# A change to a kernel

A Trainium2 kernel in raw Bass. Each change is traced through the code before it is run; then its result is given, and at the end why.

## The inputs

From the reference program:

~~~python
kernel_name = 'mk_seq_postln_d1_jaxref_r4_0ffbc5'
_drawn_inputs = setup_inputs
def setup_inputs(seed: int=0):
    np.random.seed(seed)
    _w = jnp.asarray
    def _L0_attn_setup():
        import math
        import jax, jax.numpy as jnp
        import numpy as np
        NUM_HEAD = 16
        EMB = 512
        HEAD_DIM = EMB // NUM_HEAD
        B, T = (2, 512)
        def get_slopes(n):
            start = 2 ** (-2 ** (-(math.log2(n) - 3)))
            return np.array([start * start ** i for i in range(n)], dtype=np.float32)
        key = jax.random.key(seed)
        ks = jax.random.split(key, 5)
        x = jax.random.normal(ks[0], (B, T, EMB), jnp.float32)
        def w(k, scale=0.02):
            return jax.random.normal(k, (EMB, EMB), jnp.float32) * scale
        return {'x': x, 'Wq': w(ks[1]), 'bq': jnp.zeros((EMB,), jnp.float32), 'Wk': w(ks[2]), 'bk': jnp.zeros((EMB,), jnp.float32), 'Wv': w(ks[3]), 'bv': jnp.zeros((EMB,), jnp.float32), 'Wo': w(ks[4], scale=0.02 / math.sqrt(24)), 'bo': jnp.zeros((EMB,), jnp.float32)}
    _L0_attn_in = _L0_attn_setup()
    def _L0_ffn_setup():
        import jax, jax.numpy as jnp
        import numpy as np
        D_MODEL = 512
        D_FF = 2048
        N_EXPERTS = 4
        B, S = (2, 512)
        key = jax.random.key(seed)
        ks = jax.random.split(key, 6)
        scale = 0.02
        return {'hidden_states': jax.random.normal(ks[0], (B, S, D_MODEL), dtype=jnp.float32), 'Wr': jax.random.normal(ks[1], (D_MODEL, N_EXPERTS), dtype=jnp.float32) * scale, 'br': jnp.zeros((N_EXPERTS,), dtype=jnp.float32), 'Wg': jax.random.normal(ks[2], (N_EXPERTS, D_MODEL, D_FF), dtype=jnp.float32) * scale, 'Wu': jax.random.normal(ks[3], (N_EXPERTS, D_MODEL, D_FF), dtype=jnp.float32) * scale, 'Wd': jax.random.normal(ks[4], (N_EXPERTS, D_FF, D_MODEL), dtype=jnp.float32) * scale}
    _L0_ffn_in = _L0_ffn_setup()
    _d = {'L0_attn_x': _L0_attn_in['x'], 'L0_attn_Wq': _L0_attn_in['Wq'], 'L0_attn_bq': _L0_attn_in['bq'], 'L0_attn_Wk': _L0_attn_in['Wk'], 'L0_attn_bk': _L0_attn_in['bk'], 'L0_attn_Wv': _L0_attn_in['Wv'], 'L0_attn_bv': _L0_attn_in['bv'], 'L0_attn_Wo': _L0_attn_in['Wo'], 'L0_attn_bo': _L0_attn_in['bo'], 'L0_ffn_Wr': _L0_ffn_in['Wr'], 'L0_ffn_br': _L0_ffn_in['br'], 'L0_ffn_Wg': _L0_ffn_in['Wg'], 'L0_ffn_Wu': _L0_ffn_in['Wu'], 'L0_ffn_Wd': _L0_ffn_in['Wd']}
    _x0 = _d['L0_attn_x']
    _d['L0_attn_x'] = jax.random.normal(jax.random.fold_in(jax.random.key(seed), 1), (4, 512, 512), dtype=_x0.dtype)
    del _x0
    return _d
def setup_inputs(seed=0):
    import zlib
    import numpy as np
    out = dict(_drawn_inputs(seed))
    spreads = {'L0_attn_bq': (0.0, 0.8),
     'L0_attn_bk': (0.0, 0.8),
     'L0_attn_bv': (0.0, 0.8),
     'L0_attn_bo': (0.0, 0.1),
     'L0_ffn_br': (0.0, 0.394)}
    factors = {'L0_attn_Wq': 8.0, 'L0_attn_Wk': 8.0, 'L0_attn_Wv': 4.601, 'L0_attn_Wo': 3.733}
    for name, (base, spread) in spreads.items():
        noise = np.random.default_rng([zlib.crc32(name.encode()), seed]).standard_normal(out[name].shape)
        drawn = base * np.exp(spread * noise) if base else spread * noise
        out[name] = jnp.asarray(drawn.astype(out[name].dtype))
    for name, factor in factors.items():
        out[name] = (out[name] * factor).astype(out[name].dtype)
    return out
~~~

## The kernel

This version passes the check below. Parts that the changes do not touch are left out, as marked.

~~~python
import math
from collections import deque
from contextlib import ExitStack
import numpy as np
import concourse.bass as bass
from concourse import mybir
F32 = mybir.dt.float32
F32R = mybir.dt.float32r
I32 = mybir.dt.int32
U32 = mybir.dt.uint32
ALU = mybir.AluOpType
ACT = mybir.ActivationFunctionType
AX_X = mybir.AxisListType.X
P = 128
NB, SEQ, D = 4, 512, 512
NH = 16
HD = D // NH
GH = P // HD
KT = D // P
QT = SEQ // P
NG = NB * (NH // GH)
GPB = NH // GH
NT = NB * QT
NE, FF = 4, 2048
NS = NT + NE - 1
SW = NS + NS % 2
NC = FF // P
TRASH = 4096
VW = 2 * HD + 1
EPS = 1e-5
MASKED = -1e30
C_FULL, C_SLOT, C_TOKEN = 0, NT, NT + NS
C_QSCALE = C_TOKEN + NT
C_FIRST = C_QSCALE + KT
C_LANE = C_FIRST + SW + 1
N_SMALL = C_LANE + P
WK, WQ, WV, WO = range(4)
LOW, HIGH = {WQ: 0, WK: 3}, {WQ: 1, WK: 2}
LOW_PARTS = tuple(LOW.values())
STACKED = ((HIGH[WQ], HIGH[WK]), (LOW[WQ], HIGH[WK]), (HIGH[WQ], LOW[WK]))
FIRST = {WK: P, WQ: P, WV: 2 * P, WO: D}
QUERY_TILES = ((3,), (0, 1), (2,))
KEY_TILES = ((2,), (0,), (1, 3))
PER_HEAD = len(QUERY_TILES)
U = NB * NH * PER_HEAD
PER_GROUP = GH * PER_HEAD
T0 = NT - QT
LAST = NB - 1
DONE = (GPB - 1) * GH
AHEAD = 6
NUPS, NDS, NX = 2, 4, 3
LAG, VL = 7, 10
STEPS, WORK = U + VL, U + LAG
# ... lines 54 to 60 stand in the diff
NPAIR = len(PAIRS)
U_BANKS, T_BANKS, D_BANKS = (0, 1, 7), (2, 3), (4, 5, 6)
SPLIT_BY = {0: "K", 1: "Q", 3: "V", 9: "bv_wo"}
EQ, DIFF, EXPD, MAX, POS, TILES, TMP, W, FULL, PAST = range(10)
R_DIFF, R_HOT, R_COUNT, R_PLACE, R_LANE = 3, 6, 11, 27, 28
R_ROWS = R_LANE + QT + 1
R_SLOT = R_ROWS + 3
R_OUT = R_SLOT + 4
def columns(n, part):
    return slice(FIRST[n], D) if part else slice(0, FIRST[n])
def part_of(n, m):
    return 0 if (m + 1) * P <= FIRST[n] else 1
def spans(tiles):
    at = 0
    for i in tiles:
        yield i, at, (i + 1) * P
        at += (i + 1) * P
def key_spans(tiles):
    at = 0
    for j in tiles:
        yield j, at, SEQ - j * P
        at += SEQ - j * P
def is_head_step(u, lag):
    return u >= lag and (u - lag) % PER_HEAD == 0 and (u - lag) // PER_HEAD < NB * NH
def slopes():
    start = 2 ** (-2 ** (-(math.log2(NH) - 3)))
    return [float(np.float32(start * start ** i)) for i in range(NH)]
def cost_of(job):
    kind, t = job[0], job[1]
    return {"xT": [53] * 4, "K": [213] * 12, "Q": [213] * 12, "V": [107] * 24, "bv_wo": [213] * 12,
            "OT": [53] * (3 if t // QT == LAST else 4), "OP": [213] * (9 if t // QT == LAST else 12),
            "x1t": [53] * 4, "logit": [107] * 8, "OT_last": [53] * 4, "OP_rest": [213] * 3}[kind]
class Plan:
    def __init__(self):
        self.number, self.bank, self.before, self.act_number = {}, {}, {}, {}
        self.slices = {(u, half): [] for u in range(WORK) for half in range(2)}
        self.taken_at = {u: [] for u in range(STEPS + 1)}
        self.moments_at = {}
        self.normal_at = {}
        self.flushed = {}
        self.used = {}
    def add(self, job, banks, bank=None):
        n = len(self.number)
        self.number[job] = n + 1
        if bank is None:
            bank = n % banks
        self.bank[job] = bank
        self.before[job] = self.used.get(bank)
        self.used[bank] = job
        if job[0] not in ("bv_wo", "OP", "OP_rest", "logit"):
            self.act_number[job] = len(self.act_number) + 1
def row_jobs(b, n):
# ... lines 113 to 118 stand in the diff
    first = [("xT", 0, k) for k in range(KT)] + [("K", 0), ("Q", 0), ("V", 0, 0), ("V", 0, 1)]
    for n, job in enumerate(first):
# ... lines 121 to 129 stand in the diff
            return [("x", t, job[2])]
        if kind in ("K", "Q", "V"):
            group = t * 2 if kind == "V" else t
            return [("read", "xT", group // GPB, k) for k in range(KT)] + [("split", kind)]
        if kind == "OT":
            return [("o", t // QT * NH + (DONE if t // QT == LAST else NH) - 1), ("begun", "OP", t - 1)]
        return {"OP": [("read", "OT", t)], "x1t": [("ln", t), ("begun", "logit", t - 1)], "logit": [("read", "x1t", t)], "bv_wo": [("split", kind)]}[kind]
    def flush(u):
        nonlocal pending
        for job in pending:
            plan.taken_at[u].append(job)
            plan.flushed[job] = u
            fresh.append(("read",) + job)
            if job[0] == "OP" and job[1] < T0:
# ... lines 144 to 154 stand in the diff
                if prior is not None and plan.flushed.get(prior, STEPS) + (1 - half) > u:
                    return
                queue.remove(now_job)
                ready.add(("begun",) + now_job)
                plan.add(now_job, 2)
                left = list(enumerate(cost_of(now_job)))
            i, cost = left.pop(0)
            got = plan.slices[u, half]
            if got and got[-1][0] == now_job:
                got[-1][2] = i + 1
            else:
                got.append([now_job, i, i + 1])
# ... lines 167 to 186 stand in the diff
            ready.add(("split", SPLIT_BY[u]))
        if later:
            kind, t = later.popleft()
            if kind == "moments":
                plan.moments_at[u] = t
            else:
                plan.normal_at[u] = t
                fresh.append(("ln", t))
        for t in range(2 * QT, NT):
            if plan.flushed.get(("OP", t - 2 * QT), STEPS) + X_LOAD <= u:
                ready.add(("x", t // QT, t % QT))
        if u < WORK:
            g = min(u // PER_GROUP, NG - 1)
            step = u - g * PER_GROUP
            b, m = divmod(g, GPB)
            if step == 0:
                if g == 0:
# ... lines 204 to 214 stand in the diff
            for j in range(QT):
                if next_x and ("x", next_x, j) in ready and ("xT", next_x, j) not in turned:
                    turned.append(("xT", next_x, j))
                    queue.appendleft(turned[-1])
            if m == 0 and g and step == VL:
                queue.append(("V", g // 2 + 1, 0))
# ... lines 221 to 228 stand in the diff
                        queue.remove(j)
                    queue.extendleft(reversed(first + [("K", g + 1), ("Q", g + 1)]))
            if u == U:
                for t in range(T0, NT):
                    if t > T0:
                        queue.append(("OP", t - 1))
                    queue.append(("OT", t))
                queue.append(("OP", NT - 1))
            work(u, 0, budget(u, 0))
        if is_head_step(u, VL + PER_HEAD + 2):
            ready.add(("o", (u - VL - PER_HEAD - 2) // PER_HEAD))
        if u >= U:
            ready.update(fresh)
        if u < WORK:
            work(u, 1, budget(u, 1))
        ready.update(fresh)
        fresh.clear()
# ... lines 246 to 252 stand in the diff
    for job in list(queue):
        plan.add(job, 6)
        plan.after_loop.append(job)
    plan.tail = [("OT_last", 0)] + [("OP_rest", t) for t in range(T0, NT)] + [
        ("x1t", T0), ("x1t", T0 + 1), ("logit", T0), ("x1t", T0 + 2), ("logit", T0 + 1),
        ("x1t", T0 + 3), ("logit", T0 + 2), ("logit", T0 + 3)]
    for job in plan.tail:
        plan.add(job, 6)
    return plan
def build(nc, x, Wq, bq, Wk, bk, Wv, bv, Wo, bo, Wr, br, Wg, Wu, Wd,
          c_ident, c_dist, c_before, c_small, c_qscale, out):
    SLOPE = slopes()
    plan = make_plan()
    x1_dram = nc.dram_tensor("x1_scratch", (NT * P, D), F32, kind="Internal").ap()
    x_rows = x.rearrange("b (t p) d -> b p t d", p=P)
    out_rows = out.rearrange("b t d -> (b t) d")
    with ExitStack() as ctx:
        ctx.enter_context(nc.allow_non_contiguous_dma(reason="small vectors laid across partitions"))
        def semaphore(name):
            return ctx.enter_context(nc.semaphore(name))
        banks = [ctx.enter_context(nc.psum_tensor(f"bank{i}", [P, 512], F32)) for i in range(8)]
        side_banks = banks[6:8] + banks[0:4]
        class Map:
            def __init__(self, at):
                self.at = (at + 31) // 32 * 32
            def put(self, name, shape, dtype):
                t = nc.alloc_sbuf_tensor_at(name, shape, dtype, offset=self.at)
                self.at += (4 * int(np.prod(shape[1:])) + 31) // 32 * 32
                return t
        keep = Map(nc._sbuf_addr_for_side("left"))
        ident = keep.put("ident", [P, P], F32)
        small = keep.put("small", [P, N_SMALL], F32)
        logits = keep.put("logits", [P, NT, NE], F32)
        slot_expert = keep.put("slot_expert", [P, NS], I32)
        row_token = keep.put("row_token", [P, NS], I32)
        out_token = keep.put("out_token", [P, NS], I32)
        row_weight = keep.put("row_weight", [P, NS], F32)
        consts = Map(keep.at)
        route = keep.put("route", [P, 10, NT, NE], F32)
        causal = consts.put("causal", [P, P], F32)
        key_bias = consts.put("key_bias", [P, NH, QT], F32)
        max_row = consts.put("max_row", [QT, 2, P], F32R)
        row_shift = consts.put("row_shift", [P, 1], F32)
        assert consts.at <= keep.at
        hot_pad = keep.put("hot_pad", [P, 2 * NT - 1, NE], F32R)
        hot_order = keep.put("hot_order", [P, NE], F32)
        weight_split = keep.put("weight_split", [P, 2, NT], F32R)
        stats = keep.put("stats", [P, 2, 6], F32)
        mv = keep.put("mv", [P, 2, 2], F32)
        rstd = keep.put("rstd", [P, 2, 2], F32)
        mhalf = keep.put("mhalf", [P, 2], F32)
        y_sum = keep.put("y_sum", [P, NPAIR], F32)
        y_mean = keep.put("y_mean", [P, NPAIR, 2], F32)
        y_mom = keep.put("y_mom", [P, NPAIR, 3], F32)
        y_var = keep.put("y_var", [P, NPAIR, 2], F32)
        y_rstd = keep.put("y_rstd", [P, NPAIR, 2], F32)
        y_shift = keep.put("y_shift", [P, NPAIR], F32)
        top = nc._sbuf_addr_for_side("right") // 32 * 32 - 4 * 2 * QT * D
        x_tok = Map(top).put("x_tok", [P, 2, QT, D], F32)
        raw_at = top + 4 * QT * D
        up_raw = Map(raw_at).put("up_raw", [P, NUPS, KT, 2, P], F32)
        squares = Map(raw_at).put("squares", [P, D], F32)
        p1 = Map(keep.at)
        w_hi = [p1.put(f"w_hi{n}", [P, KT, D], F32R) for n in range(3)]
        w_lo = [p1.put(f"w_lo{n}", [P, KT, D], F32R) for n in range(3)]
        after_kqv = p1.at
        w_hi.append(p1.put("w_hi3", [P, KT, D], F32R))
        w_lo.append(p1.put("w_lo3", [P, KT, D], F32R))
        dist = p1.put("dist", [P, SEQ], F32)
        late = Map(p1.at)
        lane_hot = late.put("lane_hot", [P, NT, P], F32R)
        inside = late.put("inside", [P, NT, SW + 1], F32)
        placed = late.put("placed", [P, NT, 3, SW], F32R)
        tile_counts = late.put("tile_counts", [P, 2, NT // 2 + NT, NE], F32)
        xT_hi = p1.put("xT_hi", [P, KT, SEQ], F32R)
        xT_lo = p1.put("xT_lo", [P, KT, SEQ], F32R)
        qk = p1.put("qk", [P, 4, SEQ], F32R)
        stacks_at = p1.at
        stack = p1.put("stack", [3 * HD + 1, NSTK, 2, SEQ], F32R)
        q_stack, k_stack = stack[:, :, 0, :], stack[:, :, 1, :]
# ... lines 333 to 341 left out
        bias_col = p1.put("bias_col", [P, 3, GPB], F32)
# ... lines 343 to 350 left out
        assert p1.at + 4 * 4 * KT * D <= top
        early = Map(pT_at)
        qscale = early.put("qscale", [P, D], F32)
        before = early.put("before", [P, P], F32)
# ... lines 355 to 360 left out
        x1T_hi = [m.put(f"x1T_hi{n}", [P, KT, P], F32R) for n, m in enumerate((p1, second))]
        x1T_lo = [m.put(f"x1T_lo{n}", [P, KT, P], F32R) for n, m in enumerate((p1, second))]
        assert p1.at <= top, (p1.at, top)
        assert late.at <= stacks_at
# ... lines 365 to 367 left out
        assert p2.at <= after_kqv
# ... lines 369 to 376 left out
        assert p2.at <= raw_at, p2.at
# ... lines 378 to 411 left out
        s_upraw = [semaphore(f"up_raw_loaded{n}") for n in range(NUPS)]
# ... lines 413 to 430 left out
        w_count = {w: n + 1 for n, w in enumerate(W_ORDER)}
        xT_count = {b: max(done("xT", b, k) for k in range(KT)) for b in range(NB)}
        kqv_done = max(done("K", NG - 1), done("Q", NG - 1), done("V", NG // 2 - 1, 1))
# ... lines 434 to 446 left out
        def o_heads(t):
            b = t // QT
            return b * NH + (DONE if b == LAST else NH)
# ... lines 450 to 459 left out
        def sync(sp):
# ... lines 461 to 467 left out
            def load_first_part(h, n, low):
                rows = slice(h * HD, (h + 1) * HD)
                for r, (q_part, k_part) in enumerate(STACKED):
                    part = k_part if n == WK else q_part
                    if (part in LOW_PARTS) == low:
                        sp.dma_start(stack[r * HD:(r + 1) * HD, h, 1 if n == WK else 0, :].bitcast(F32),
                                     qk[rows, part, :].bitcast(F32)).then_inc(s_stack[h], 16)
            def load_first_stack(h, n, job):
                sp.wait_ge(s_side_act, plan.act_number[job])
                load_first_part(h, n, False)
                sp.wait_ge(s_side_dve, plan.number[job])
                load_first_part(h, n, True)
            def load_stacks(hd):
                g, h = divmod(hd, GH)
                sp.wait_ge(s_side_dve, max(done("K", g), done("Q", g)))
                if hd >= NSTK:
                    sp.wait_ge(s_sT, (hd - NSTK + 1) * PER_HEAD)
                for r, (q_part, k_part) in enumerate(STACKED):
                    sp.dma_start(stack[r * HD:(r + 1) * HD, hd % NSTK, :, :].bitcast(F32),
                                 stack_rows(h, q_part, k_part)).then_inc(s_stack[hd % NSTK], 16)
            def load_row(hd):
                sp.wait_ge(s_maxrow, hd + 1)
                sp.dma_start(q_stack[3 * HD:3 * HD + 1, hd % NSTK, :].rearrange("p (i n) -> p i n", i=QT).bitcast(F32),
                             max_row[:, hd % 2, :].bitcast(F32)).then_inc(s_rowin[hd % 2], 16)
            def store_x1(t):
                sp.wait_ge(s_ln, t + 1)
                sp.dma_start(x1_dram[t * P:(t + 1) * P, :], x1_row(t)).then_inc(s_x1[t % NX], 16)
            def load_up(c, e):
                n, idx = (c * NE + e) % NUPS, c * NE + e
                if idx >= NUPS:
                    pc, pe_ = divmod(idx - NUPS, NE)
                    sp.wait_ge(s_uphi, (idx - NUPS + 1) * KT)
                    sp.wait_ge(s_uplo, up_pool_count(pc, pe_))
                    if pc:
                        sp.wait_ge(s_uplo_dve, pc)
                cols = slice(c * P, (c + 1) * P)
                for half, W_ in enumerate((Wg, Wu)):
                    sp.dma_start(up_raw[:, n, :, half, :],
                                 W_[e].rearrange("(k p) f -> p k f", p=P)[:, :, cols]).then_inc(s_upraw[n], 16)
            def load_down(c, e):
                idx = c * NE + e
                if idx >= NDS:
                    sp.wait_ge(s_dhi, idx - NDS + 1)
                    sp.wait_ge(s_dlo, idx - NDS + 1)
                sp.dma_start(down_raw[:, idx % NDS, :],
                             Wd[e, c * P:(c + 1) * P, :]).then_inc(s_downraw[idx % NDS], 16)
            sp.dma_start(ident[:, :], c_ident).then_inc(s_ident, 16)
            for j in range(QT):
                load_x(0, j)
            sp.dma_start(small[:, :], c_small).then_inc(s_const, 16)
            for n, vec in enumerate((bk, bq, bv)):
                sp.dma_start(bias_col[:, n, :], vec.rearrange("(m p) -> p m", p=P)).then_inc(s_const, 16)
            load_weight(WK, 1)
            load_weight(WQ, 1)
            sp.dma_start(dist[:, :], c_dist).then_inc(s_const2, 16)
            sp.dma_start(before[:, :], c_before).then_inc(s_const2, 16)
            sp.dma_start(bo_row[:, :], bo.partition_broadcast(P)).then_inc(s_const2, 16)
            sp.dma_start(br_row[:, :], br.partition_broadcast(P)).then_inc(s_const2, 16)
            sp.dma_start(wr[:, :, :], Wr.rearrange("(k p) e -> p k e", p=P)).then_inc(s_const2, 16)
            load_weight(WV, 1)
            load_weight(WO, 0)
            for j in range(QT):
                load_x(1, j)
            for h in (0, 1):
                load_first_stack(h, WK, ("K", 0))
            for h in (0, 1):
                load_first_stack(h, WQ, ("Q", 0))
            next_stack = GH
            for u in range(STEPS):
                if is_head_step(u, ROW_AT):
                    load_row((u - ROW_AT) // PER_HEAD)
                for _ in range(2):
                    if (next_stack < NB * NH and plan.flushed[("Q", next_stack // GH)] <= u
                            and (next_stack < NSTK or (next_stack - NSTK) * PER_HEAD + PER_HEAD - 1 + LAG < u)):
                        load_stacks(next_stack)
                        next_stack += 1
                for t in [job[1] for job in plan.taken_at[u] if job[0] == "OP" and job[1] < T0]:
                    sp.wait_ge(s_side_dve, done("OP", t))
                    if t + 2 * QT < NT:
                        load_x(t // QT + 2, t % QT)
                    elif t == T0 - 1:
                        for e in range(NUPS):
# ... lines 550 to 558 stand in the diff
            for e in range(NE):
                load_down(0, e)
            for c in range(NC):
                for pr in range(NPAIR):
                    if pr < NE and c + 1 < NC:
                        load_down(c + 1, pr)
                    if c + 1 < NC and pr == 4:
                        for e in range(NUPS):
                            load_up(c + 1, e)
                for e in range(NE - NUPS):
                    if c + 1 < NC:
                        load_up(c + 1, e + NUPS)
        def tensor(pe):
            def products(bank_ap, st_hi, st_lo, mv_hi, mv_lo, tiles, i0, i1):
                steps = [(a, b, k) for k in tiles for a, b in ((st_hi, mv_hi), (st_lo, mv_hi), (st_hi, mv_lo))]
                for i in range(i0, min(i1, len(steps))):
                    a, b, k = steps[i]
                    mm = pe.matmul(bank_ap, a(k), b(k), start=(i == 0), stop=(i == len(steps) - 1))
                return mm
            def side(job, i0, i1):
                kind, t = job[0], job[1]
                bank = side_banks[plan.bank[job]]
                prior = plan.before[job]
                if i0 == 0 and prior is not None:
                    pe.wait_ge(s_side_dve, plan.number[prior])
                if i0 == 0 and prior is None and plan.number[job] > KT:
                    if plan.bank[job] < 4:
                        pe.wait_ge(s_biased, U)
                    else:
                        pe.wait_ge(s_exp, U)
                        pe.wait_ge(s_maxrow, NB * NH)
                if kind == "xT":
                    j = job[2]
                    if t == 0:
                        pe.wait_ge(s_ident, 16)
                    if i0 == 0:
                        pe.wait_ge(s_x[t % 2][j], 16 * (t // 2 + 1))
                    for k in range(i0, i1):
                        mm = pe.transpose(bank[:, k * P:(k + 1) * P], x_tok[:, (t + 1) % 2, j, k * P:(k + 1) * P], ident[:, :])
                elif kind in ("K", "Q"):
                    n, m = {"K": WK, "Q": WQ}[kind], t % GPB
                    cols = slice(m * P, (m + 1) * P)
                    if i0 == 0:
                        pe.wait_ge(s_whi, w_count[n, part_of(n, m)])
                        if part_of(n, m) == 0:
                            pe.wait_ge(s_wlo, n + 1)
                        else:
                            pe.wait_ge(s_wlo1, n + 1)
                        pe.wait_ge(s_side_dve, xT_count[t // GPB])
                    mm = products(bank[:, :], lambda k: w_hi[n][:, k, cols], lambda k: w_lo[n][:, k, cols],
                                  lambda k: xT_hi[:, k, :], lambda k: xT_lo[:, k, :], range(KT), i0, i1)
                elif kind == "V":
                    half = job[2]
                    heads = slice(t * 2 * P % D, t * 2 * P % D + 2 * P)
                    if i0 == 0:
                        if heads.stop <= FIRST[WV]:
                            pe.wait_ge(s_whi, w_count[WV, 0])
                            pe.wait_ge(s_wlo, WV + 1)
                        else:
                            pe.wait_ge(s_whi, w_count[WV, 1])
                            pe.wait_ge(s_wlo1, WV + 1)
                        pe.wait_ge(s_side_dve, xT_count[t * 2 // GPB])
                    for n in range(2):
                        j = slice((2 * half + n) * P, (2 * half + n + 1) * P)
                        a, b = max(i0 - 12 * n, 0), min(i1 - 12 * n, 12)
                        if a < b:
                            mm = products(bank[:, n * 2 * P:(n + 1) * 2 * P],
                                          lambda k: xT_hi[:, k, j], lambda k: xT_lo[:, k, j],
                                          lambda k: w_hi[WV][:, k, heads], lambda k: w_lo[WV][:, k, heads], range(KT), a, b)
                elif kind == "bv_wo":
                    if i0 == 0:
                        pe.wait_ge(s_bv, 1)
                        pe.wait_ge(s_wo, 1)
                    mm = products(bank[:, :], lambda k: oT_hi[:, k, :], lambda k: oT_lo[:, k, :],
                                  lambda k: w_hi[WO][:, k, :], lambda k: w_lo[WO][:, k, :], range(KT), i0, i1)
                elif kind == "OT":
                    b, i = divmod(t, QT)
                    if i0 == 0:
                        pe.wait_ge(s_o, o_heads(t))
                    for k in range(i0, i1):
                        mm = pe.transpose(bank[:, k * P:(k + 1) * P], o_tok[:, b % 2, i, k * P:(k + 1) * P], ident[:, :])
                elif kind == "OT_last":
                    pe.wait_ge(s_o, NB * NH)
                    for i in range(QT):
                        mm = pe.transpose(bank[:, i * P:(i + 1) * P], o_tok[:, LAST % 2, i, (KT - 1) * P:], ident[:, :])
                elif kind == "OP":
                    if i0 == 0:
                        pe.wait_ge(s_side_dve, done("OT", t))
# ... lines 647 to 650 left out
                elif kind == "OP_rest":
# ... lines 652 to 654 left out
                elif kind == "x1t":
# ... lines 656 to 659 left out
                else:
                    w2 = wr_split[:, :, :, :].rearrange("p k s e -> p k (s e)")
                    if i0 == 0:
                        pe.wait_ge(s_side_dve, done("x1t", t))
# ... lines 664 to 667 left out
                if i1 == len(cost_of(job)):
# ... lines 669 to 696 left out
            def unit_values(u):
# ... lines 698 to 701 left out
                if u % (2 * PER_GROUP) == 0:
                    pe.wait_ge(s_side_dve, max(done("V", g // 2, 0), done("V", g // 2, 1)))
# ... lines 704 to 708 left out
                for j, at, _ in key_spans(KEY_TILES[n]):
# ... lines 710 to 721 left out
            for job in list(plan.number)[0:KT + 4]:
                side(job, 0, len(cost_of(job)))
            for u in range(STEPS):
                if u < U:
                    unit_scores(u)
                if LAG <= u < U + LAG:
# ... lines 728 to 730 left out
                if u < WORK:
# ... lines 732 to 735 left out
                if u < WORK:
# ... lines 737 to 740 left out
            head_values(NB * NH - 1)
            for job in plan.after_loop + plan.tail:
                side(job, 0, len(cost_of(job)))
# ... lines 744 to 749 left out
            for t in range(NT):
                if t % NB == 0:
                    pe.wait_ge(s_route, R_LANE + t // NB + 1)
# ... lines 753 to 764 left out
            def up_pair(c, pr):
# ... lines 766 to 777 left out
                for n, s in enumerate(PAIRS[pr]):
# ... lines 779 to 786 left out
                    for q, (a, w, k) in enumerate(seq):
# ... lines 788 to 800 left out
            def down_slot(c, s):
# ... lines 802 to 809 left out
                for q, (a, w) in enumerate(((hT_hi, 0), (hT_lo, 0), (hT_hi, 1))):
# ... lines 811 to 823 left out
            for pr in range(NPAIR):
# ... lines 825 to 827 left out
                for done_pr in DOWN_WITH.get(pr, ()):
# ... lines 829 to 834 left out
        def scalar(act):
# ... lines 836 to 842 left out
            def take(job):
# ... lines 844 to 848 left out
                if kind == "xT":
                    if t:
                        act.wait_ge(s_side, max(done("K", t * GPB - 1), done("Q", t * GPB - 1), done("V", t * GPB // 2 - 1, 1)))
                    hi = act.activation(xT_hi[:, :, job[2] * P:(job[2] + 1) * P],
                                        bank[:, :].rearrange("p (k n) -> p k n", k=KT), ACT.Copy)
                elif kind in ("K", "Q"):
                    n, m = {"K": WK, "Q": WQ}[kind], t % GPB
# ... lines 856 to 862 left out
                elif kind == "V":
                    j = slice(2 * job[2], 2 * job[2] + 2)
                    if t >= 2:
                        act.wait_ge(s_pv, (2 * t - 2) * PER_GROUP)
                    hi = act.activation(v[:, t % 2, j, :, 0:HD],
                                        bank[:, :].rearrange("p (j h d) -> p j h d", j=2, h=2 * GH), ACT.Copy)
                elif kind == "OT":
# ... lines 870 to 872 left out
                elif kind == "OT_last":
                    act.wait_ge(s_side, done("OP", NT - 1))
                    hi = act.activation(oT_hi[:, :, :].rearrange("p k n -> p (k n)"), bank[:, :], ACT.Copy)
                else:
                    if t == T0 + 1:
                        act.wait_ge(s_sT, U)
                    elif t:
                        act.wait_ge(s_side, done("logit", t - (2 if t > T0 else 1)))
# ... lines 881 to 903 left out
            def unit_split(u):
                n = sum(width for _, _, width in key_spans(KEY_TILES[u % PER_HEAD]))
# ... lines 906 to 918 left out
            def split_up(c, e):
                idx = c * NE + e
                act.wait_ge(s_upraw[idx % NUPS], 32 * (idx // NUPS + 1))
# ... lines 922 to 925 left out
                for k in range(KT):
                    act.activation(up_w[0][k][:, e, :], up_raw[:, idx % NUPS, k, :, :].rearrange("p g f -> p (g f)"),
# ... lines 928 to 935 left out
            for k in range(KT):
                take(("xT", 0, k))
            split_weight(WQ, 0)
            take(("K", 0))
            split_weight(WV, 0)
            take(("Q", 0))
            split_weight(WK, 1)
            split_weight(WQ, 1)
            act.wait_ge(s_side_dve, done("Q", 0))
            for h in (2, 3):
                for r, (q_part, k_part) in enumerate(STACKED):
                    act.dma_start(stack[r * HD:(r + 1) * HD, h, :, :].bitcast(F32),
                                  stack_rows(h, q_part, k_part)).then_inc(s_stack[h], 16)
            take(("V", 0, 0))
            take(("V", 0, 1))
            split_weight(WV, 1)
            for u in range(STEPS):
                for job in plan.taken_at[u]:
                    take(job)
                if LAG < u <= U + LAG:
# ... lines 956 to 960 left out
                if LAG <= u < U + LAG:
# ... lines 962 to 964 left out
                if u - U + PER_GROUP in UP_STEPS:
                    split_up(0, UP_STEPS.index(u - U + PER_GROUP))
            head_values(NB * NH - 1)
# ... lines 968 to 976 left out
            for e in range(NUPS, NE):
# ... lines 978 to 981 left out
            take(("x1t", T0))
# ... lines 983 to 1029 left out
            for c in range(NC):
                for pr in range(NPAIR):
# ... lines 1032 to 1034 left out
                    if c == NC - 1:
# ... lines 1036 to 1038 left out
                        for done_pr in DOWN_WITH.get(pr - 1, ()):
# ... lines 1040 to 1048 left out
                    if c == NC - 1:
                        for done_pr in DOWN_WITH.get(pr - 1, ()):
# ... lines 1051 to 1065 left out
        def vector(dve):
# ... lines 1067 to 1071 left out
            def take(job):
# ... lines 1073 to 1078 left out
                if kind == "xT":
# ... lines 1080 to 1082 left out
                elif kind in ("K", "Q"):
                    n, m = {"K": WK, "Q": WQ}[kind], t % GPB
                    lo = dve.scalar_tensor_tensor(qk[:, LOW[n], :], bank[:, :], bias_col[:, n, m:m + 1],
                                                  qk[:, HIGH[n], :].bitcast(F32), ALU.add, ALU.subtract)
                elif kind == "V":
# ... lines 1088 to 1091 left out
                elif kind == "bv_wo":
                    dve.wait_ge(s_const2, 16 * 5)
                    lo = dve.tensor_tensor(bo_row[:, :], bank[:, :], bo_row[:, :], ALU.add)
                elif kind in ("OT", "OT_last"):
# ... lines 1096 to 1098 left out
                elif kind in ("OP", "OP_rest"):
# ... lines 1100 to 1102 left out
                    elif NX <= t < T0:
                        dve.wait_ge(s_x1[t % NX], x1_count(t - NX))
                        dve.wait_ge(s_side, done("x1t", t - NX))
# ... lines 1106 to 1110 left out
                elif kind == "x1t":
# ... lines 1112 to 1140 left out
            def unit_masked(u):
                hd, n = divmod(u, PER_HEAD)
                dve.wait_ge(s_sT, u + 1)
                if n == 0 and hd + 1 < NB * NH:
# ... lines 1145 to 1147 left out
                starts = [at // P for _, at, _ in key_spans(KEY_TILES[n])]
# ... lines 1149 to 1161 left out
            for k in range(KT):
                take(("xT", 0, k))
            split_weight(WQ)
            take(("K", 0))
            split_weight(WV)
            take(("Q", 0))
            take(("V", 0, 0))
            take(("V", 0, 1))
            for u in range(STEPS):
# ... lines 1171 to 1176 left out
                if LAG <= u < U + LAG:
                    unit_masked(u - LAG)
                if u < U:
# ... lines 1180 to 1182 left out
            head_values(NB * NH - 1)
# ... lines 1184 to 1193 left out
            take(("x1t", T0))
# ... lines 1195 to 1202 left out
            dve.wait_ge(s_side_dve, done("logit", NT - 1))
# ... lines 1204 to 1206 left out
            assert steps[0] == R_DIFF
# ... lines 1208 to 1210 left out
            assert steps[0] == R_HOT
# ... lines 1212 to 1218 left out
            assert steps[0] == R_COUNT
# ... lines 1220 to 1240 left out
            assert steps[0] == R_PLACE
            step(dve.tensor_tensor(placed[:, :, 0, :], inside[:, :, 0:SW],
                                   small[:, C_TOKEN:C_TOKEN + NT].unsqueeze(2).to_broadcast([P, NT, SW]), ALU.mult))
            assert steps[0] == R_LANE
            for n in range(QT):
                tiles = slice(n * NB, (n + 1) * NB)
                dve.tensor_tensor(lane_hot[:, tiles, :], small[:, C_LANE:C_LANE + P].unsqueeze(1).to_broadcast([P, NB, P]),
                                  lane_of[:, tiles].unsqueeze(2).to_broadcast([P, NB, P]), ALU.is_equal).then_inc(s_route, 1)
# ... lines 1249 to 1251 left out
            assert steps[0] == R_ROWS
# ... lines 1253 to 1258 left out
            assert steps[0] == R_SLOT
# ... lines 1260 to 1263 left out
            assert steps[0] == R_OUT
# ... lines 1265 to 1274 left out
            def gate_pair(c, pr):
# ... lines 1276 to 1280 left out
                for n, s in enumerate(PAIRS[pr]):
# ... lines 1282 to 1319 left out
            for c in range(NC):
                for pr in range(NPAIR):
# ... lines 1322 to 1332 left out
                    if c == NC - 1:
                        for done_pr in DOWN_WITH.get(pr - 1, ()):
                            final_row(done_pr)
                        for done_pr in DOWN_WITH.get(pr, ()):
                            final_pair(done_pr)
                for s in range(NS if c + 1 < NC else 0):
                    if s == 0:
                        dve.wait_ge(s_uphi, (c + 1) * NE * KT + 1)
                        dve.tensor_tensor(up_w[1][0][:, 0, :],
                                          up_raw[:, (c + 1) * NE % NUPS, 0, :, :].rearrange("p g f -> p (g f)"),
# ... lines 1343 to 1353 left out
        def gpsimd(pool):
# ... lines 1355 to 1426 left out
            def head_values(hd):
                g, h = divmod(hd, GH)
                b, m = divmod(g, GPB)
# ... lines 1430 to 1434 left out
                if b >= 2 and g % GPB == 0 and h == 0:
                    pool.wait_ge(s_side, done("OT", (b - 2) * QT + QT - 1))
                pool.tensor_tensor(o_tok[:, b % 2, :, m * P + h * HD:m * P + (h + 1) * HD], pv_sum[:, hd % 2, :, :],
                                   row_inv[:, hd % 2, :].unsqueeze(2).to_broadcast([P, QT, HD]), ALU.mult).then_inc(s_o, 1)
            def unit_low(u):
                n = sum(width for _, _, width in key_spans(KEY_TILES[u % PER_HEAD]))
# ... lines 1441 to 1443 left out
            def split_up(c, e, parts=range(KT)):
                idx = c * NE + e
                for k in parts:
# ... lines 1447 to 1449 left out
                    pool.tensor_tensor(up_w[1][k][:, e, :], up_raw[:, idx % NUPS, k, :, :].rearrange("p g f -> p (g f)"),
                                       up_w[0][k][:, e, :].bitcast(F32), ALU.subtract).then_inc(s_uplo, 1)
            for u in range(STEPS):
                if LAG < u <= U + LAG:
# ... lines 1454 to 1456 left out
                for b in range(NB):
                    first = b * GPB * PER_GROUP - 1 if b else PER_GROUP
                    if first <= u < first + QT:
                        add_bias_to_x(b, u - first)
                for e, step in enumerate(UP_STEPS):
                    if 0 <= u - U + PER_GROUP - step < KT:
                        split_up(0, e, [u - U + PER_GROUP - step])
                if is_head_step(u, VL + PER_HEAD + 1):
                    head_values((u - VL - PER_HEAD - 1) // PER_HEAD)
            head_values(NB * NH - 1)
            split_up(0, NUPS)
            for t in range(T0, NT):
                inverse_deviation(t)
            for e in range(NUPS + 1, NE):
# ... lines 1471 to 1551 left out
def kernel(**inputs):
# ... lines 1553 to 1557 left out
    for name, a in named + list(constants().items()):
# ... lines 1559 to 1561 left out
    out = nc.dram_tensor("out_dram", (NB, SEQ, D), F32, kind="ExternalOutput").ap()
# ... lines 1563 to 1565 left out
~~~

## The check

Each version is built for the chip and then run in the instruction-level simulator with its race detector on. The run must end, and the outputs must be finite and agree with the reference within bounds. A version can fail by a data race, a semaphore race, a deadlock, NaN or inf, wrong values, a read of memory that it has not written, or a refusal by the build. The simulator fills memory that was never written with NaN and refuses most reads of bytes that still belong to an earlier tile.

## Change 1, to the kernel above

~~~diff
--- before.py
+++ after.py
@@ -54,7 +54,7 @@
 ROW_AT = LAG - PER_HEAD
 NP, NSTK, NMAX = 4, 6, 3
 CENTRE = 192
-UP_STEPS = (5, 9)
+UP_STEPS = (14, 18)
 DOWN_WITH = {2: (0,), 3: (1,), 4: (2,), 5: (3,), 6: (4,), 7: (5,), 8: (6,), 9: (7,)}
 DOWN_AFTER = (8, 9)
 PAIRS = [tuple(s for s in (s0, s0 + 1) if s < NS) for s0 in range(0, NS, 2)]
@@ -113,6 +113,7 @@
     kinds = ((1, "OP"), (3, "logit"), (0, "OT"), (2, "x1t"))
     return [(kind, b * QT + n - lag) for lag, kind in kinds if 0 <= n - lag < QT]
 KQ_STEP, KQ_DUE = 2, 9
+SHARE = ((370,) * GPB, (440, 580, 590, 450), (440, 580, 590, 450), (400, 420, 430, 430), (560,))
 X_LOAD = 3
 def make_plan():
     plan = Plan()
@@ -121,9 +122,8 @@
         plan.add(job, 2, n if job[0] == "xT" else None)
         plan.flushed[job] = 0
     ready = {("begun", "OP", -1), ("begun", "logit", -1)} | {("x", b, j) for b in range(2) for j in range(QT)} | {("read",) + job for job in first}
-    queue, left, now_job, pending, later = deque(), [], None, [], deque()
-    rows_due, fresh = deque(), []
-    row_counts = (0, 3, 2, 2), (0, 2, 2, 3)
+    queue, left, now_job, pending, later, over = deque(), [], None, [], deque(), 0
+    fresh = []
     def needs(job):
         kind, t = job[0], job[1]
         if kind == "xT":
@@ -144,11 +144,13 @@
                 later.append(("moments", job[1]))
                 later.append(("normal", job[1]))
         pending = []
-    def work(u, half, budget):
-        nonlocal left, now_job
+    def work(u, half, share):
+        nonlocal left, now_job, over
+        budget, over = share - over, 0
         while budget > 0 and (left or queue):
             if not left:
-                now_job = next((j for j in queue if all(k in ready for k in needs(j))), None)
+                order = sorted(queue, key=lambda j: rank(u, half, j))
+                now_job = next((j for j in order if all(k in ready for k in needs(j))), None)
                 if now_job is None:
                     return
                 prior = plan.used.get(len(plan.number) % 2)
@@ -167,20 +169,25 @@
             budget -= cost
             if not left:
                 pending.append(now_job)
-    def owed():
-        return sum(c for _, c in left) + sum(sum(cost_of(j)) for j in queue)
+        over = max(-budget, 0)
+    def rank(u, half, job):
+        g = min(u // PER_GROUP, NG - 1)
+        if job[0] in ("K", "Q"):
+            later_rows = g % GPB == 2 and 0 < g // GPB < LAST
+            return 3 if later_rows and kq_owed(g, u) / (2 * max(KQ_DUE - u % PER_GROUP, 1) - half) < 0.8 * SHARE[g // GPB][g % GPB] else 1
+        if job[0] == "V" and g % GPB:
+            return (3, 1, 3)[g % GPB - 1]
+        return {"xT": 0, "OT": 0, "x1t": 1, "logit": 1 if g // GPB == LAST else 4}.get(job[0], 2)
+    def kq_owed(g, u):
+        later_kq = 2 * 12 * 213 if u - g * PER_GROUP < KQ_STEP and 0 < g < NG - 1 else 0
+        now = sum(c for _, c in left) if left and now_job[0] in ("K", "Q") else 0
+        return later_kq + now + sum(sum(cost_of(j)) for j in queue if j[0] in ("K", "Q"))
     next_x, turned = 0, []
     def budget(u, half):
         g = min(u // PER_GROUP, NG - 1)
         step = u - g * PER_GROUP
-        if g == NG - 1:
-            return max(owed() / (2 * (WORK - u) - half), 430)
-        later_kq = 2 * 12 * 213 if step < KQ_STEP and g else 0
-        last = max([n for n, j in enumerate(queue) if j[0] in ("K", "Q")], default=-1)
-        due = later_kq + sum(sum(cost_of(j)) for j in list(queue)[:last + 1])
-        if due or left and now_job[0] in ("K", "Q"):
-            due += sum(c for _, c in left)
-        return max((owed() + later_kq) / (2 * (PER_GROUP - step) - half), due / (2 * max(KQ_DUE - step, 1) - half))
+        due = kq_owed(g, u)
+        return max(SHARE[g // GPB][g % GPB] if u < U else SHARE[NB][0], due / (2 * max(KQ_DUE - step, 1) - half))
     for u in range(STEPS):
         flush(u)
         if u in SPLIT_BY:
@@ -204,11 +211,11 @@
                     queue.extend([("K", 1), ("Q", 1), ("bv_wo", 0)])
                 elif m == 0:
                     queue.appendleft(("V", g // 2, 1))
-                    rows_due.extend((b - 1, n) for n in range(QT + 3))
                 elif m == 1 and b or g == 2:
                     queue.appendleft(("V", b * GPB // 2 + 1, 1))
-                for _ in range(row_counts[b == LAST][m] if b else 0):
-                    queue.extend(row_jobs(*rows_due.popleft()))
+                if m == 1 and b:
+                    for n in range(QT + 3):
+                        queue.extend(row_jobs(b - 1, n))
                 if m == GPB - 1 and b + 1 < NB:
                     next_x = b + 1
                     queue.append(("V", (g + 1) // 2, 0))
@@ -221,8 +228,6 @@
             if step == KQ_STEP and 0 < g < NG - 1:
                 if g == 1:
                     queue.extend([("K", 2), ("Q", 2), ("V", 1, 0)])
-                elif m == 2 and 0 < b < LAST:
-                    queue.extend([("K", g + 1), ("Q", g + 1)])
                 else:
                     first = [j for j in queue if j[0] == "xT" or m == 0 and j[0] == "V"]
                     for j in first:
@@ -246,7 +251,7 @@
     plan.rest = list(left) and [(now_job, left[0][0])] or []
     plan.rest_jobs = list(queue)
     plan.pending = list(pending)
-    assert not later and not rows_due
+    assert not later
     plan.after_loop = []
     for bank in range(2, 6):
         plan.used.pop(bank, None)
@@ -550,9 +555,9 @@
                             load_up(0, e)
                 if u in plan.normal_at:
                     store_x1(plan.normal_at[u])
-                if u - QT in [U - PER_GROUP + step for step in UP_STEPS]:
-                    load_up(0, UP_STEPS.index(u - QT - U + PER_GROUP) + NUPS)
             assert next_stack == NB * NH
+            for e in range(NUPS, NE):
+                load_up(0, e)
             for t in range(T0, NT):
                 store_x1(t)
             sp.wait_ge(s_route, 1)
~~~

### Trace

1. Hunks in order.
 - `UP_STEPS` goes from (5, 9) to (14, 18): the steps where Scalar and GpSimd split `up_raw[0]` and `up_raw[1]` into `up_w`.
 - `SHARE`: matmul budget per half step, by batch and group.
 - `over` replaces `rows_due`; `row_counts` goes.
 - `work` carries overshoot and picks by `rank`.
 - `owed` is dropped; `rank` and `kq_owed` are added; `budget` is rewritten.
 - Row jobs of batch b-1 are all queued at m == 1.
 - The separate K/Q append for m == 2 goes.
 - The assertion becomes `assert not later`.
 - Sync issues `load_up(0, 2)` and `load_up(0, 3)` after its loop.
 No tile, shape or semaphore is new.

2. Constants: `PER_GROUP` = 12, U = 192, NG = 16, `WORK` = 199, `STEPS` = 202, T0 = 12. Is either split outside a loop now? Scalar tests `u - U + PER_GROUP in UP_STEPS`: u = 194 and 198, both below 202. GpSimd needs `0 <= u - U + PER_GROUP - step < KT`: u = 194..197 and 198..201. The last trip is 201, so all eight parts run. Closed exactly at the limit.

3. Can sync hang at the moved loads? `load_up(0, 2)` waits `s_uphi` >= 4, and `load_up(0, 3)` waits 8. Scalar supplies both by u = 198. The `s_uplo` increments come from GpSimd's loop, finished at 201. Neither split waits on `store_x1(T0)`, which now follows the loads. GpSimd's `split_up(0, NUPS)` precedes `inverse_deviation(t)`, and Scalar's `for e in range(NUPS, NE)` precedes `take(("x1t", T0))`. The chain is loop splits, load, split 2 and 3, then layer norm. No edge returns; closed.

4. Could `up_raw` overwrite live x? It starts at `top + 4 * QT * D`, which is `x_tok` slot 1. Batch b uses slot `(b + 1) % 2`, so batch 2 is its last user. The loads still follow `sp.wait_ge(s_side_dve, done("OP", t))` for t = 11. The order is by wait, so a schedule shift does not break it. Scalar's split at 194 needs sync to have passed the OP 11 trip, which step 7 times.

5. Are job numbers and bank waits still consistent? `plan.add` runs when a job starts, and another starts only with `left` empty. The two-bank rule keeps `plan.flushed.get(prior, STEPS) + (1 - half) > u`, and the tensor engine still waits `s_side_dve` on `plan.number[prior]`. The Trainium skill's PSUM page says two engines on one bank and quadrant collide even at other columns; this wait covers bank reuse. Closed.

6. Can K, Q or V arrive too late, leaving the tensor engine waiting on its own later work?
 - Group 3: four xT jobs need two banks, so they end at step 2 half 0. The fresh reads let K 4 start at step 4. Due is 5112 over 10 halves there, or about 511, above the 370 share, so K and Q end near step 9.
 - V(2, 0) costs 2568; six halves at 370 give 2220, so about 350 spills into group 4.
 - V(2, 1) is then queued on the left and starts within step 0. Started work stays in `left`, so K/Q at step 2 cannot displace it. It ends near step 3, before values at step 10.
 - Group 6: K/Q has rank 3 until its required rate reaches 0.8 * 590 = 472, then 1. A V in progress delays it at most a few halves, and the due term divides by `max(KQ_DUE - step, 1)`, so the remaining cost is paid off around steps 9 to 10.
 - Group 14: V(7, 0) is queued at step 10 of group 12, when K/Q is about finished, and starts there. V(7, 1) is rank 1 at step 0 of group 14 and starts before step 2.
 V before step 10 and the stacks before the next group are met, with a small margin.

7. Does OP 11 come in time? The rows of batch 2 total 4 * 3836 = 15344, queued at u = 156. Group 13 gives 10080, less 5112 for K/Q and about 970 of V: about 4000. Group 14 gives 10320 less 7680: about 2640. Group 15 gives 10320. The sum of about 16960 covers 15344 with about 1600 spare. OP 11 therefore ends some steps before U, and Scalar's first split at 194 waits on a load already issued. The earlier batches have 49440 against about 46912, and OP 3 ends during group 6, so x for batch 2 is ready by group 7.

8. Can a job stay half issued at `WORK`? The old budget divided `owed()` over the remaining halves; the new one is 560. The last rows cost 4 * (159 + 1917) = 8304 against 14 * 560 = 7840. The after-loop tensor code runs `plan.after_loop + plan.tail` with full ranges and does not print any use of `plan.rest`, so a partial job would be dangerous. Trace:
 - Head 59 is ready after half 0 of U: 15 + 177 = 192. OT 12 runs in U half 1.
 - It flushes at U+1, so OP 12 starts in U+1 half 1: 3, 3, 2 and 1 matmuls with carries 79, 158 and 24. It ends in U+3 half 0 with 323 left; OT 13 takes 159 there.
 - OP 13 starts in U+4 half 1: again 3, 3, 2, 1, ending in U+6 half 0. OT 14 fits in the 164 surplus beyond its own cost.
 - OP 14 needs the read of OT 14, which flushes at U+7. Nothing starts in U+6 half 1.
 So `left` is empty, and OP 14, OT 15, OP 15 go to `after_loop`.

9. Step 8 assumes batch 2's logit 11 does not delay OT 12 past U half 1. A one-step shift would leave OP 13 with one matmul unissued. OP 11 must flush, then moments and normal take one u each, then x1t and the logit. With about 1600 spare the logit lands near U-1 or in the idle half 0 of U; exact trip not settled. This is the thinnest margin.

10. Are the three leftovers covered? `plan.add(job, 6)` gives banks, with banks 2 to 5 popped. For those `side` waits `s_biased`, or `s_exp` and `s_maxrow`, to their final counts. OT 14 flushes at U+7 below `STEPS`, so it is in `taken_at`. The Scalar and Vector code that takes `after_loop` is left out, so it carries no verdict.

11. Is `later` empty at the end? Each OP below T0 adds two entries, drained one per u. OP 11 flushes before U, leaving ample trips. Closed.

12. Weighing: memory order remains by semaphores whatever the schedule. The residual risk is a hang from step 9's shift or a tight V. The riskiest new access is the later `up_raw` reload, closed by `sp.wait_ge(s_uphi, (idx - NUPS + 1) * KT)` with the `s_uplo` wait. The forecast is a pass.

Verdict before the run: it passes the check (chance of passing: 75 in 100).

### Result

The version deadlocked.

~~~text
DeadlockException: Deadlock detected!
simulate(): machine quiescent with 18 timeline(s) still parked — deadlock:
  core 0 I-10184: parked on SemWait { wait: SyncWait { sync_type: semaphore, id: 166, ant_name: Some("side_taken"), wait_mode: sem_ge_imm, wait_value: Some(118), wait_reg: None }, receive_overhead_ns: 12 }
  core 0 I-1891: parked on SemWait { wait: SyncWait { sync_type: semaphore, id: 208, ant_name: Some("up_hi"), wait_mode: sem_ge_imm, wait_value: Some(9), wait_reg: None }, receive_overhead_ns: 35 }
  core 0 I-27190: parked on SemWait { wait: SyncWait { sync_type: semaphore, id: 165, ant_name: Some("side_hi_taken"), wait_mode: sem_ge_imm, wait_value: Some(91), wait_reg: None }, receive_overhead_ns: 7 }
[cut]
~~~

## Trying a fix

Steps 8 and 9 found it: OP 13 stays in `left`, so its end is never issued. It has number 117; OT 14, first in `after_loop`, has 118 and Scalar number 91. `side_taken` 118 is the tensor engine before OP 14; `side_hi_taken` 91 is likely Vector at OT 14. `work` must finish a started job in its last half.

~~~diff
--- before.py
+++ after.py
@@ -148,5 +148,5 @@
         nonlocal left, now_job, over
         budget, over = share - over, 0
-        while budget > 0 and (left or queue):
+        while (budget > 0 or left and u == WORK - 1 and half) and (left or queue):
             if not left:
                 order = sorted(queue, key=lambda j: rank(u, half, j))
~~~

In half 1 of `WORK - 1` a started job now runs to its end, whatever the shares gave. OP 13 gets its remaining matmuls and its increment, flushes one u later and is taken in the loop. OT 14 to OP 15 go whole to `after_loop`, with numbers that the counts reach. The shares, ranks and reload order stay. The risk is left-out Scalar or Vector code that handles only a shorter `after_loop`, or a second fault behind the hang; a pass remains likely. Chance of passing: 80 in 100.

The patched version passed the check.

The run bears out that finishing the started job in the last half removes the deadlock. It does not show the schedule, and the patched version was not run on a chip. The patch cures the fault; it gives up only the 560 cap in that half. `assert not later` could also require an empty `left`. The message names no engine, so "is the tensor engine before OP 14" is an inference, and which trip delayed OP 13 stays unprinted.

## Why change 1 failed

The last trip that calls `work` must leave no job started, because `plan.after_loop` copies only `queue` and no printed tensor code issues the rest of a started job. The lines under `if i1 == len(cost_of(job))` are left out; that they hold the job's increment is inferred from the counts that the waits expect. Before the change, `owed() / (2 * (WORK - u) - half)` divided by 1 in the last half, so the budget covered everything owed and a started job ran to its end. The fixed `SHARE[NB][0]` dropped that guarantee. The code decides: an omitted increment would hang a chip too.

The trace in hindsight. Step 8 asked the right question and saw that no printed code uses `plan.rest`. It then closed on one timeline: "So `left` is empty". Step 9 named a shift of this kind but left it at "exact trip not settled", and step 12 still forecast a pass. Step 10 inherited the timeline of step 8: with OP 13 unfinished, OT 14 cannot start in the loop, so four jobs and not three are left over, and OT 14 is not in `taken_at`.

Step 7's spare of 1600 was the false support. It added shares as if unused budget could be kept. `budget, over = share - over, 0` carries only overshoot, and the `return` for a job that is not ready discards the rest of the half. Following the batch 2 rows trip by trip through groups 13 to 15 would have shown which of them are still queued at u = 192. Recounting OP 13 one step later gives 3, 3 and 2 of 9 matmuls by u = 198; which delay it was is not printed by a run.

Step 8 named the old division of `owed()`, but no step weighed the guarantee that it gave in the last half. Step 12's tight V hang is not shown by the message; the patched version passed with the V schedule unchanged.

To carry over. When a work planner's owed-based budget becomes a fixed one, check that its last slot finishes any started job, or that later code issues the remainder. Do not count a total of shares as work done when budget unused by a waiting queue is lost.
